# A change to a kernel

A Trainium2 kernel in raw Bass. Each change is traced through the code before it is run; then its result is given, and at the end why.

## The inputs

The reference program's inputs, by name, type and shape:

~~~text
x: float32 [16, 128, 144]
cond_1152: float32 [16, 144]
L0_cond_w_qkv: float32 [144, 432]
L0_cond_b_qkv: float32 [432]
L0_cond_w_proj: float32 [144, 144]
L0_cond_b_proj: float32 [144]
L0_cond_w_fc1: float32 [144, 576]
L0_cond_b_fc1: float32 [576]
L0_cond_w_fc2: float32 [576, 144]
L0_cond_b_fc2: float32 [144]
L0_cond_w_ada: float32 [144, 864]
L0_cond_b_ada: float32 [864]
~~~

## The kernel

This version passes the check below. Parts that the changes do not touch are left out, as marked.

~~~python
from contextlib import ExitStack
import numpy as np
import concourse.bass as bass
from concourse import mybir
F32 = mybir.dt.float32
BF16 = mybir.dt.bfloat16
ACT = mybir.ActivationFunctionType
ALU = mybir.AluOpType
AX = mybir.AxisListType
B, N, D, H = 16, 128, 144, 16
HD = D // H
HID = 4 * D
P = 128
EPS = 1e-6
SCALE = float(HD) ** -0.5
LEFT = D - P
PARTS = 3
SPLIT_ROWS = 6 * LEFT
LROWS = SPLIT_ROWS + PARTS
GB = 2
GT = GB * N
GROUPS = B // GB
FIRST = 2 * GB
LOADS = [(0, 2), (2, 4), (4, 6), (6, 8), (8, 12), (12, 16)]
CROWS, CBIAS = 80, 64
WROWS = 112
FEW = LEFT + 1
WARM = 4
QUADS = 4
TILE = 32
PACK = 3
MROW = PACK * HD
RING = 3
VRING = 3
SLOT = 11
VSTEP = QUADS * TILE + SLOT
VCOLS = QUADS * VSTEP
HCH = [(0, 128), (128, 128), (256, 128), (384, 96), (480, 96)]
NCH = len(HCH)
C_K, C_B, C_Q, C_V, C_P, C_F = 0, 128, 256, 384, 384 + D, 384 + 2 * D
WCOLS = C_F + HID
SETS = [(C_K, C_Q), (C_Q, C_P), (C_P, C_F), (C_F, WCOLS)]
KEYS, QUERIES, PROJ, HIDDEN = range(4)
PART_STEPS = [(KEYS, 0), (QUERIES, 0), (KEYS, 1), (QUERIES, 1), (PROJ, 0), (PROJ, 1), (HIDDEN, 0), (HIDDEN, 1)]
def build(nc, x, cond, w_main, w_left, w_few, w_fc2, w_ada, masks, out):
    ctx = ExitStack()
    with ctx:
        def sb(name, shape, dt=F32):
            return ctx.enter_context(nc.sbuf_tensor(name, shape, dt))
        def sem(name):
            return ctx.enter_context(nc.semaphore(name))
        lower = ctx.enter_context(nc.psum_tensor("lower", [P, 4, 512], F32))
        upper = ctx.enter_context(nc.psum_tensor("upper", [P, 4, 512], F32))
        def bank(i):
            return (lower, upper)[i // 4][:, i % 4, :]
        left_d = nc.dram_tensor("left_d", [2, B, 2 * LEFT], F32, kind="Internal").ap()
        gate_d = nc.dram_tensor("gate_d", [B, 2 * D], F32, kind="Internal").ap()
# ... lines 58 to 60 left out
        epsilon = sb("epsilon", [P, GB])
        mhalf = sb("mhalf", [P, 4])
        warm = sb("warm", [P, P], BF16)
        few = sb("few", [P, 2 + PACK + 3])
# ... lines 65 to 115 left out
        pr = sb("pr", [P, 2, D])
        first_gelu = sb("first_gelu", [P, 1])
        hg = sb("hg", [P, 2, NCH, GT])
        fr = sb("fr", [P, 2, GB, D])
# ... lines 120 to 142 left out
        p1_done, max_ready, nmt_done, qa_ready = sem("p1_done"), sem("max_ready"), sem("nmt_done"), sem("qa_ready")
        p2_done, ex_ready, pv_done, ot_copied = sem("p2_done"), sem("ex_ready"), sem("pv_done"), sem("ot_copied")
        tr_done, rd_ready, at_ready = sem("tr_done"), sem("rd_ready"), sem("at_ready")
        alt_step, alt_ready, att_done, att_copied = sem("alt_step"), sem("alt_ready"), sem("att_done"), sem("att_copied")
# ... lines 147 to 156 left out
        LAST_UNIT = 15
        def hidden_bank(g, c):
            if g == 0:
                return bank(5)[:, (c % 2) * GT:(c % 2 + 1) * GT]
            if g == 1:
                return (bank(6), bank(1)[:, GT:2 * GT], bank(2), bank(3), bank(5))[c]
            return bank(2 + c % 4)
        def early_chunks(u):
            return u - (B - 4) if B - 4 <= u < B - 2 else None
        def maxima_bank(b):
            return bank(3)[:, 2 * N:3 * N] if b == 0 else bank(0 if b == 1 else 6)[:, 0:N]
        def is_batch(b):
            return 0 <= b < B
        def k_group(u):
            return u // 2 + 2 if u % 2 == 0 and 0 <= u // 2 + 2 < GROUPS else None
        def q_group(u):
            return u // 2 + 2 if u % 2 == 1 and 0 <= u // 2 + 2 < GROUPS else None
        def turn_group(u):
            return (u + 5) // 2 if u % 2 == 1 and (u + 5) // 2 < GROUPS + 2 else None
        def tok(b):
            return slice((b % GB) * N, (b % GB + 1) * N)
        def rows(j):
            return slice(TILE * j, TILE * (j + 1))
        def slots(r):
            v = vp[:, r, :].rearrange("p (j w) -> p j w", w=VSTEP)[:, :, 0:QUADS * TILE]
            return v.rearrange("p j (a x) -> p a j x", x=TILE)
        @block.sync
        def _(sp):
            def x_load(i):
                lo, hi = LOADS[i]
                sp.dma_start(xs[:, lo:hi, :], x_tok[:, lo:hi, :]).then_inc(x_in[i], 16)
            def left_rows_load(n, lo, hi):
                sp.dma_start(wlf[:, lo:hi], w_left[:, lo:hi]).then_inc(wl_in[n], 16)
            def left_rows_out(f):
                sp.wait_ge(rows_ready, 2 * f + 2)
                sp.dma_start(left_d[f], left_r[:, 2 * f * LEFT:2 * (f + 1) * LEFT]).then_inc(left_out[f], 16)
            def left_rows_in(f):
                src = left_d[f]
                sp.wait_ge(left_out[f], 16)
                sp.dma_start(bl[f][:, :, :], bass.AP(tensor=src.tensor, offset=src.offset,
                             ap=[[0, P], [1, B * 2 * LEFT]])).then_inc(bl_in[f], 16)
# ... lines 198 to 221 left out
            def fourth_heads(g):
                p = g % RING
                sp.wait_ge(k_copied, g - 1)
                sp.dma_start(qt[2 * TILE:P, p, 1, :], kt[0:2 * TILE, p, 1, :]).then_inc(fourth_in, 16)
                for i in range(2):
                    for j in range(2):
                        src, dst = TILE * (2 + j) + HD * i, TILE * (2 * i + j) + HD * i
                        sp.dma_start(k4[dst:dst + HD, p, :], kt[src:src + HD, p, 1, :]).then_inc(fourth_in, 16)
            def gates_load(i, f, lo, hi):
                src = gate_d[lo:hi, f * D:(f + 1) * D]
                sp.dma_start(gates[:, lo:hi, f * D:(f + 1) * D], bass.AP(tensor=src.tensor, offset=src.offset,
                             ap=[[0, P], [2 * D, hi - lo], [1, D]])).then_inc(gates_in[i], 16)
# ... lines 234 to 257 left out
        def _(pool):
# ... lines 259 to 262 left out
            for m in (ident, ident_b):
                nc.gpsimd.affine_select(out=m[:, :], in_=m[:, :], compare_op=ALU.not_equal, fill=1.0, base=0,
                                        pattern=[[-1, P]], channel_multiplier=1).then_inc(consts, 1)
            nc.gpsimd.memset(mhalf[:, :], -0.5).then_inc(ones_set, 1)
            nc.gpsimd.memset(vp[:, :, :].rearrange("p r w -> p (r w)"), 0.0).then_inc(slots_set, 1)
            pool.wait_ge(silu_step, 2)
# ... lines 269 to 271 left out
            for b in range(GB):
                pool.wait_ge(ve_first, b + 1)
                nc.gpsimd.tensor_tensor(rs[:, b:b + 1], ve[:, b:b + 1], mhalf[:, 0:1], ALU.pow).then_inc(rs_first, 1)
            nc.gpsimd.memset(zeros[:, :], 0.0).then_inc(ones_set, 1)
            nc.gpsimd.memset(epsilon[:, :], EPS).then_inc(ones_set, 1)
# ... lines 277 to 283 left out
            def normalise_first(g):
                for b in range(g * GB, (g + 1) * GB):
                    pool.wait_ge(rs_ready, g)
                    ins = nc.gpsimd.tensor_scalar(xn[:, g, b % GB, :], xs[:, b, :], mv[:, b, 0:1], rs[:, b:b + 1],
                                                  ALU.subtract, ALU.mult)
                ins.then_inc(xn_ready, 1)
            def rstd(g):
                c = slice(g * GB, (g + 1) * GB)
                pool.wait_ge(ve_ready, g)
                nc.gpsimd.tensor_tensor(rs[:, c], ve[:, c], mhalf[:, 0:GB], ALU.pow).then_inc(rs_ready, 1)
            def weight_adds(step):
                n, part = PART_STEPS[step]
                lo, hi = SETS[n]
                pool.wait_ge(w_cast, step + 1)
                nc.gpsimd.tensor_tensor((wlr, wl)[part][:, lo:hi], wlt[:, lo:hi], (wlf[0:LROWS], wlr)[part][:, lo:hi],
                                        ALU.add).then_inc((w_rest, wl_ready)[part], 1)
            def left_parts(G):
# ... lines 301 to 303 left out
                L = lt[:, p, :, 0:SPLIT_ROWS].rearrange("p b (r w) -> p b r w", w=LEFT)
                a1 = L[:, :, 0]
                def times(v, r):
                    return v[:, :, None, :].to_broadcast([P, GB, r, LEFT])
# ... lines 308 to 319 left out
            def mask_keys(g):
                p = g % RING
                pool.wait_ge(k_copied, g - 1)
                nc.gpsimd.tensor_tensor(km[:, p, :, :], kt[:, p, 0:1, :].to_broadcast([P, PACK, GT]),
                                        few[:, 2:2 + PACK, None].to_broadcast([P, PACK, GT]), ALU.mult).then_inc(km_ready, 1)
# ... lines 325 to 338 left out
            def residual(n):
                pool.wait_ge(pr_ready, n + 1)
                nc.gpsimd.tensor_tensor(x1[:, n, :], pr[:, n % 2, :], xs[:, n, :], ALU.add).then_inc(x1_ready, 1)
            def rstd2(g):
                c = slice(g * GB, (g + 1) * GB)
                pool.wait_ge(mv2_ready, GB * (g + 1))
                nc.gpsimd.tensor_tensor(ve2[:, c], mv2[:, c, 1], epsilon[:, :], ALU.add).then_inc(ve2_ready, 1)
                pool.wait_ge(ve2_ready, g + 1)
                nc.gpsimd.tensor_tensor(rs2[:, c], ve2[:, c], mhalf[:, 0:GB], ALU.pow).then_inc(rs2_ready, 1)
            rstd(1)
            normalise_first(1)
# ... lines 350 to 356 left out
            for u in range(0, LAST_UNIT + 1):
# ... lines 358 to 363 left out
                if k_group(u) is not None:
                    mask_keys(k_group(u))
                if u >= 2 and turn_group(u + 1) is not None:
                    left_parts(turn_group(u + 1))
                if u >= B - 2:
                    left_parts(GROUPS + 2 + u - (B - 2))
                rows_first = (u % 2 == 0 or u == 3) and 2 <= u < B - 2
                if rows_first:
                    alt_parts(u)
                if u == 0:
                    weight_adds(3)
                if u < 4:
                    weight_adds(4 + u)
                if is_batch(u - 2):
                    residual(u - 2)
                if u in (1, 3, 5, 7):
                    rstd((u + 7) // 2)
                if u in (8, 10, 12, 14):
                    rstd2((u - 8) // 2)
                if not rows_first and u < B - 1:
                    alt_parts(u)
            def residual2(g, p):
                for b in range(GB):
                    pool.wait_ge(fr_ready, GB * g + b + 1)
                    if g >= 2:
                        pool.wait_ge(y_out[p], 16 * (g // 2))
                    nc.gpsimd.tensor_tensor(yo[:, p, b], fr[:, p, b], x1[:, g * GB + b, :], ALU.add).then_inc(y_ready, 1)
            for g in range(GROUPS - 1):
                if g == 0:
                    alt_parts(B - 1)
                    residual(B - 2)
                if g == 1:
                    residual(B - 1)
                if g + 4 < GROUPS:
                    rstd2(g + 4)
                    left_parts(GROUPS + g + 4)
                residual2(g, g % 2)
        @block.scalar
        def _(act):
            act.dma_start(xs[:, 0:GB, :], x_tok[:, 0:GB, :]).then_inc(x_in[0], 16)
            act.wait_ge(cond_in, 16)
            nc.scalar.activation(ce[:, :], cs[:, :], ACT.Exp, scale=-1.0).then_inc(silu_exp, 1)
            act.wait_ge(ada_done, 1)
            for q in range(2):
                nc.scalar.activation(mod[:, q, :], bank(2 + q)[:, 0:B], ACT.Copy, bias=float(q)).then_inc(mod_ready, 1)
            for q in range(2):
                nc.scalar.activation(modl[:, q, :], bank(2 + q)[0:LEFT, B:2 * B], ACT.Copy, bias=float(q)).then_inc(mod_ready, 1)
            def left_rows_copy(f, src):
                act.wait_ge((ada_done, gates_done)[f], (2, 1)[f])
                for q in range(2):
                    c = (2 * f + q) * LEFT
                    nc.scalar.activation(left_r[:, c:c + LEFT], src[:, q * LEFT:(q + 1) * LEFT], ACT.Copy, bias=float(q))\
                        .then_inc(rows_ready, 1)
            def weight_casts(step):
                n, part = PART_STEPS[step]
                lo, hi = SETS[n]
                if part == 0:
                    act.wait_ge(wl_in[max(n - 1, 0)], 16)
                    act.wait_ge(few_in, 16)
                else:
                    act.wait_ge(w_rest, n + 1)
                nc.scalar.activation(wlt[:, lo:hi], (wlf[0:LROWS], wlr)[part][:, lo:hi], ACT.Copy,
                                     scale=few[0:LROWS, part:part + 1]).then_inc(w_cast, 1)
            def modulate(G, src):
                ph, g, p = G // GROUPS, G % GROUPS, G % RING
                act.wait_ge(xt_done, G + 1)
                for b in range(GB):
                    s = g * GB + b
                    nc.scalar.activation(ht[:, p, b * N:(b + 1) * N], src[:, b * N:(b + 1) * N], ACT.Identity,
                                         bias=mod[:, 2 * ph, s:s + 1],
                                         scale=mod[:, 2 * ph + 1, s:s + 1]).then_inc(ht_ready, 1)
            def modulate_first(b, src):
                act.wait_ge((xt_first, xt_done)[b], 1)
                nc.scalar.activation(ht[:, 0, tok(b)], src, ACT.Identity, bias=mod[:, 0, b:b + 1],
                                     scale=mod[:, 1, b:b + 1]).then_inc(ht_ready, 1)
            def left_first(G, src):
                for b in range(G * GB, (G + 1) * GB):
                    nc.scalar.activation(hlf[0:LEFT, b * N:(b + 1) * N], src[:, tok(b)], ACT.Identity,
                                         bias=modl[:, 0, b:b + 1], scale=modl[:, 1, b:b + 1]).then_inc(hlf_ready, 1)
            def left_copy(G):
                nc.scalar.activation(hl[:, G % RING, :], bank(1)[0:LROWS, GT:GT + GT // 2].bitcast(BF16),
                                     ACT.Copy).then_inc(hl_ready, 1)
            def exponents(b):
                for i in range(2):
                    act.wait_ge(p2_done, QUADS * b + 2 * i + 2)
                    nc.scalar.activation(ex[:, b % 2, 2 * i:2 * i + 2, :], lower[:, 2 * i:2 * i + 2, :], ACT.Exp,
                                         scale=SCALE).then_inc(ex_ready, 1)
            def result_copy(b):
                act.wait_ge(pv_done, b + 1)
                nc.scalar.activation(ot[:, b % 2, :], bank(4)[:, 0:2 * N], ACT.Copy).then_inc(ot_copied, 1)
            def both_copy(p, t, src, keys):
                for i in range(2):
                    half = slice(2 * TILE * i, 2 * TILE * (i + 1))
                    mm = nc.scalar.activation(qt[half, p, 1, t], src[0:2 * TILE], ACT.Copy)
                    if keys:
                        mm = nc.scalar.activation(k4[half, p, t], src[2 * TILE:4 * TILE], ACT.Copy,
                                                  scale=few[2 * TILE:4 * TILE, 2 + PACK + i:3 + PACK + i])
                return mm
            def keys_copy(g):
                act.wait_ge(b_done, g)
                if g == 1:
                    both_copy(g % RING, slice(0, GT), bank(5)[:, 0:GT], False).then_inc(both_copied, 1)
                else:
                    nc.scalar.activation(kt[:, g % RING, :, :].rearrange("p h t -> p (h t)"), bank(5), ACT.Copy)\
                        .then_inc(k_copied, 1)
                    nc.scalar.activation(qt[0:2 * TILE, g % RING, 1, :], bank(5)[0:2 * TILE, GT:2 * GT], ACT.Copy)\
                        .then_inc(both_copied, 1)
            def queries_copy(g):
                act.wait_ge(q_done, g)
                nc.scalar.activation(qt[:, g % RING, 0, :], bank(6 if g == 1 else 5)[:, 0:GT], ACT.Copy).then_inc(q_copied, 1)
            def attended_copy(b):
                act.wait_ge(att_done, b + 1)
                nc.scalar.activation(att[:, b % 2, :], bank(0)[:, 0:N], ACT.Copy).then_inc(att_copied, 1)
                nc.scalar.activation(atl[:, b % 2, :], bank(0)[0:LROWS, N:N + N // 2].bitcast(BF16), ACT.Copy)\
                    .then_inc(att_copied, 1)
            def first_queries(b, src):
                act.wait_ge(q0_done, b + 1)
                nc.scalar.activation(qt[:, 0, 0, tok(b)], src, ACT.Copy).then_inc(q0_copied, 1)
            def first_both(b, src):
                act.wait_ge(b0_done, b + 1)
                both_copy(0, tok(b), src, b == 1).then_inc(both0_copied, 1)
            def gelu(g, c):
                m = HCH[c][1]
                src = hg[0:m, 0, c, :] if g == 0 and c < 4 else hidden_bank(g, c)[0:m, 0:GT]
                act.wait_ge(f1_done, NCH * g + c + 1)
                if g >= 2:
                    act.wait_ge(f2_done, GB * (g - 1))
                nc.scalar.activation(hg[0:m, g % 2, c, :], src, ACT.Gelu_apprx_tanh).then_inc(g_ready, 1)
            act.wait_ge(mod_ready, 4)
            modulate_first(0, bank(1)[:, 0:N])
            left_rows_copy(0, bank(0)[0:B, 448:448 + 2 * LEFT])
            modulate_first(1, bank(2)[:, 0:N])
            act.wait_ge(few_in, 16)
            first_queries(0, bank(7)[:, 0:N])
            first_both(0, bank(6)[:, 0:N])
            first_both(1, bank(6)[:, 0:N])
            first_queries(1, bank(7)[:, 0:N])
            modulate(1, bank(0))
            act.wait_ge(hlf_zero, 2)
            left_first(1, bank(0)[0:LEFT, GT:2 * GT])
            act.wait_ge(gates_done, 1)
            nc.scalar.activation(gate_r[:, :], bank(1)[0:B, 0:2 * D], ACT.Copy).then_inc(gates_copied, 1)
            left_rows_copy(1, bank(1)[0:B, 416:416 + 2 * LEFT])
            weight_casts(0)
            weight_casts(1)
            exponents(0)
            keys_copy(1)
            queries_copy(1)
            modulate(2, bank(1))
            left_copy(2)
            weight_casts(2)
            for u in range(0, LAST_UNIT + 1):
                if is_batch(u + 1):
                    exponents(u + 1)
                if u == B - 1:
                    act.wait_ge(raw_copied, 2)
                    for c in range(NCH):
                        gelu(0, c)
                if is_batch(u):
                    result_copy(u)
                if k_group(u) is not None:
                    keys_copy(k_group(u))
                if q_group(u) is not None:
                    queries_copy(q_group(u))
                if early_chunks(u) is not None:
                    c = 2 * early_chunks(u)
                    act.wait_ge(f1_done, c + 2)
                    nc.scalar.activation(hg[:, 0, c:c + 2, :].rearrange("p c t -> p (c t)"), bank(5),
                                         ACT.Copy).then_inc(raw_copied, 1)
                if u == 1:
                    act.wait_ge(f1_mod_done, 1)
                    for q in range(2):
                        nc.scalar.activation(mod[:, 2 + q, :], bank(7)[:, q * B:(q + 1) * B], ACT.Copy, bias=float(q))\
                            .then_inc(mod_ready, 1)
                    act.wait_ge(mod_ready, 6)
                if is_batch(u - 1):
                    attended_copy(u - 1)
                G = turn_group(u)
                if G is not None:
                    modulate(G, bank(1))
                if u == 0:
                    weight_casts(3)
                if u < 4:
                    weight_casts(4 + u)
                if u == B - 2:
                    nc.scalar.activation(first_gelu[:, :], mhalf[:, 0:1], ACT.Gelu_apprx_tanh)
            for g in range(1, GROUPS):
                for c in range(NCH):
                    gelu(g, c)
                    if g == 1 and c == 1:
                        modulate(GROUPS + 2, bank(0))
                    if g == 1 and c == 3:
                        attended_copy(B - 1)
                    if c == (4 if g == 1 else 2) and g + 2 < GROUPS:
                        modulate(GROUPS + g + 2, bank(0))
        @block.vector
        def _(dve):
            nc.vector.memset(warm[:, :], 1.0).then_inc(warm_set, 1)
            nc.vector.memset(ct[CBIAS:CBIAS + 1, 1, :], 1.0).then_inc(silu_ready, 1)
            nc.vector.memset(hlf[:, :], 0.0).then_inc(hlf_zero, 1)
            dve.wait_ge(hlf_zero, 1)
            nc.vector.memset(hlf[0:2 * LEFT, :], 1.0).then_inc(hlf_zero, 1)
            dve.wait_ge(silu_exp, 1)
            nc.vector.tensor_scalar(cr[:, :, :], ce[:, :, :], 1.0, None, ALU.add).then_inc(silu_step, 1)
            dve.wait_ge(silu_step, 1)
            nc.vector.reciprocal(ce[:, :, :], cr[:, :, :]).then_inc(silu_step, 1)
            def sums(g):
                dve.wait_ge(x_in[min(g, 4 + (g - 4) // 2)], 16)
                for b in range(g * GB, (g + 1) * GB):
                    nc.vector.bn_stats(st[:, b, :], xs[:, b, :]).then_inc(stat_step, 1)
            def statistics(g):
                lo, hi = g * GB, (g + 1) * GB
                if g > 2 and g != 5:
                    sums(g)
                for b in range(lo, hi):
                    dve.wait_ge(stat_step, b + 1)
                    nc.vector.bn_aggr(mv[:, b, :], st[:, b, :]).then_inc(mv_ready, 1)
                dve.wait_ge(mv_ready, hi)
                nc.vector.tensor_scalar(ve[:, lo:hi], mv[:, lo:hi, 1], EPS, None, ALU.add).then_inc(ve_ready, 1)
            dve.wait_ge(x_in[0], 16)
            for b in range(GB):
                nc.vector.bn_stats(st[:, b, :], xs[:, b, :]).then_inc(stat_step, 1)
                dve.wait_ge(stat_step, b + 1)
                nc.vector.bn_aggr(mv[:, b, :], st[:, b, :]).then_inc(mv_ready, 1)
                dve.wait_ge(mv_ready, b + 1)
                nc.vector.tensor_scalar(ve[:, b:b + 1], mv[:, b, 1:2], EPS, None, ALU.add).then_inc(ve_first, 1)
            def normalise(G):
                ph, g, p = G // GROUPS, G % GROUPS, G % RING
                if G >= RING:
                    dve.wait_ge(xt_done, G - RING + 1)
                for b in range(GB):
                    s = g * GB + b
                    src, stats, rstd = ((xs, mv, rs), (x1, mv2, rs2))[ph]
                    ins = nc.vector.tensor_scalar(xn[:, p, b, :], src[:, s, :], stats[:, s, 0:1], rstd[:, s:s + 1],
                                                  ALU.subtract, ALU.mult)
                ins.then_inc(xn_ready, 1)
            for b in range(GB):
                dve.wait_ge(rs_first, b + 1)
                nc.vector.tensor_scalar(xn[:, 0, b, :], xs[:, b, :], mv[:, b, 0:1], rs[:, b:b + 1],
                                        ALU.subtract, ALU.mult).then_inc((xn_first, xn_ready)[b], 1)
            dve.wait_ge(hlf_zero, 2)
            dve.wait_ge(mod_ready, 4)
            for b in range(GB):
                if b == 1:
                    sums(1)
                dve.wait_ge((xt_first, xt_done)[b], 1)
                nc.vector.tensor_scalar(hlf[0:LEFT, b * N:(b + 1) * N], bank(4 - b)[0:LEFT, 0:N],
                                        modl[:, 1, b:b + 1], modl[:, 0, b:b + 1], ALU.mult, ALU.add).then_inc(hlf_ready, 1)
            def mask_first(b, keys):
                dve.wait_ge(k0_done, b + 1)
                nc.vector.tensor_tensor(km[:, 0, :, tok(b)], keys[:, None, 0:N].to_broadcast([P, PACK, N]),
                                        few[:, 2:2 + PACK, None].to_broadcast([P, PACK, N]), ALU.mult).then_inc(km0_ready, 1)
            def keys_first(n, t, src):
                dve.wait_ge((b0_done, b_done)[n], 1)
                for i in range(2):
                    half = slice(2 * TILE * i, 2 * TILE * (i + 1))
                    ins = nc.vector.tensor_scalar(k4[half, n, t], src[2 * TILE:4 * TILE],
                                                  few[2 * TILE:4 * TILE, 2 + PACK + i:3 + PACK + i], None, ALU.mult)
                ins.then_inc(fourth_keys, 1)
# ... lines 623 to 627 left out
            def row_maxima(b, behind=(None, None)):
                r, src = b % 2, lower if b == 0 else upper
                for j in range(2):
                    dve.wait_ge(p1_done, QUADS * b + j + 1)
# ... lines 632 to 640 left out
            def add_maxima(b):
                dve.wait_ge(nmt_done, b + 1)
                if b // GB >= 2:
                    dve.wait_ge(fourth_in, 5 * 16 * (b // GB - 1))
                nc.vector.tensor_tensor(qa[:, b % 2, :, :], qt[:, (b // GB) % RING, :, tok(b)],
                                        maxima_bank(b)[:, None, :].to_broadcast([P, 2, N]), ALU.add).then_inc(qa_ready, 1)
            def divide(b, src):
                v = src[:, 0:2 * N].rearrange("p (a w) -> p a w", a=4)[:, :, 0:4 * SLOT]
                v = v.rearrange("p a (j s) -> p a j s", s=SLOT)
                d = rd[:, b % 2, :].rearrange("p (a j) -> p a j", j=4)
                dve.wait_ge(tr_done, b + 1)
                nc.vector.reciprocal(d, v[:, :, :, HD]).then_inc(rd_ready, 1)
                dve.wait_ge(rd_ready, b + 1)
                nc.vector.tensor_tensor(at[:, b % 2, :].rearrange("p (a j d) -> p a j d", j=4, d=HD), v[:, :, :, 0:HD],
                                        d[:, :, :, None].to_broadcast([P, 4, 4, HD]), ALU.mult).then_inc(at_ready, 1)
            def values_copy(b):
                dve.wait_ge(v_done, b + 1)
                nc.vector.tensor_copy(slots(b % VRING)[:, :, :, 0:HD],
                                      bank(2)[:, 0:D].rearrange("p (a j d) -> p a j d", j=4, d=HD)).then_inc(v_copied, 1)
            def gate(b):
                dve.wait_ge(proj_done, b + 1)
                if b >= 2:
                    dve.wait_ge(x1_ready, b - 1)
                nc.vector.tensor_tensor(pr[:, b % 2, :], bank(7)[:, 0:D], gates[:, b, 0:D], ALU.mult).then_inc(pr_ready, 1)
            def statistics2(g):
                for b in range(g * GB, (g + 1) * GB):
                    dve.wait_ge(x1_ready, b + 1)
                    nc.vector.bn_stats(st2[:, b, :], x1[:, b, :]).then_inc(st2_done, 1)
                dve.wait_ge(st2_done, GB * (g + 1))
                for b in range(g * GB, (g + 1) * GB):
                    nc.vector.bn_aggr(mv2[:, b, :], st2[:, b, :]).then_inc(mv2_ready, 1)
            def left_copy(G, part):
                dve.wait_ge(xt_done, G + 1)
                nc.vector.tensor_copy(hl[:, G % RING, :], part.bitcast(BF16)).then_inc(hl_ready, 1)
            dve.wait_ge(ones_set, 6)
            row_maxima(0, (None, lambda: mask_first(1, bank(5))))
            statistics(2)
            add_maxima(0)
            row_maxima(1)
            dve.wait_ge(k_done, 1)
            nc.vector.tensor_tensor(km[:, 1, :, :], bank(4)[:, None, 0:GT].to_broadcast([P, PACK, GT]),
                                    few[:, 2:2 + PACK, None].to_broadcast([P, PACK, GT]), ALU.mult).then_inc(km1_ready, 1)
            keys_first(1, slice(0, GT), bank(5)[:, 0:GT])
            add_maxima(1)
            dve.wait_ge(slots_set, 1 + VRING)
            statistics(3)
            values_copy(0)
            for u in range(0, LAST_UNIT + 1):
                if is_batch(u + 2):
                    row_maxima(u + 2)
                if u in (1, 5, 6):
                    statistics((u + 7) // 2 if u < 6 else 7)
                if u in (7, 9, 11, 13):
                    statistics2((u - 7) // 2)
                if u % 2 == 0 and u // 2 + 3 < GROUPS + 3:
                    G = u // 2 + 3
                    if G < GROUPS:
                        dve.wait_ge(rs_ready, G)
                    else:
                        dve.wait_ge(rs2_ready, G - GROUPS + 1)
                    normalise(G)
                if u == 2:
                    sums(5)
                if u == B - 1:
                    dve.wait_ge(rs2_ready, 4)
                    normalise(GROUPS + 3)
                if is_batch(u - 2):
                    if u in (2, 6):
                        dve.wait_ge(gates_in[(u - 2) // 4], 16)
                    gate(u - 2)
                if is_batch(u + 2):
                    add_maxima(u + 2)
                def left_over():
                    left_copy(turn_group(u), bank(2)[0:LROWS, GT:GT + GT // 2])
                if u == B - 3:
                    left_over()
                if is_batch(u) and u < B - 1:
                    divide(u, bank(3))
                if is_batch(u + 1):
                    values_copy(u + 1)
                if turn_group(u) is not None and u < B - 3:
                    left_over()
                if u == 0:
                    nc.vector.memset(hg[96:97, :, NCH - 1, :], 1.0).then_inc(set_by_dve, 1)
                if u == 2:
                    statistics(5)
            dve.wait_ge(gates_in[2], 16)
            def gate2(g, p, last=False):
                for b in range(GB):
                    dve.wait_ge(f2_done, GB * g + b + 1)
                    if g >= 2:
                        dve.wait_ge(y_ready, GB * (g - 1))
                    nc.vector.tensor_tensor(fr[:, p, b, :], bank(6 + b)[:, 0:D], gates[:, g * GB + b, D:2 * D],
                                            ALU.mult).then_inc(fr_ready, 1)
                    if last:
                        dve.wait_ge(fr_ready, GB * g + b + 1)
                        dve.wait_ge(y_out[p], 16 * (g // 2))
                        nc.vector.tensor_tensor(yo[:, p, b], fr[:, p, b], x1[:, g * GB + b, :],
                                                ALU.add).then_inc(last_ready, 1)
            for g in range(GROUPS):
                if g == 0:
                    divide(B - 1, bank(4)[:, GT:2 * GT])
                    gate(B - 2)
                if g == 1:
                    gate(B - 1)
                if g + 2 < GROUPS:
                    left_copy(GROUPS + g + 2, bank(1)[0:LROWS, 0:GT // 2])
                if g + 4 < GROUPS:
                    statistics2(g + 4)
                if g == 0:
                    gate2(g, g % 2)
                if g + 4 < GROUPS:
                    dve.wait_ge(rs2_ready, g + 5)
                    normalise(GROUPS + g + 4)
                if g > 0:
                    gate2(g, g % 2, g == GROUPS - 1)
        @block.tensor
        def _(pe):
            def keep_warm(n):
                for _ in range(n):
                    nc.tensor.matmul(bank(7), warm[:, :], warm[:, None, :].to_broadcast([P, WARM, P]), start=True, stop=True)
            def ada_product(dst, c0, m, transposed=True, cols=None):
                for c, n in ((0, CROWS), (1, CBIAS + 1)):
                    cond_t = ct[0:n, c, :]
                    w = wa[0:n, c, c0:c0 + m] if cols is None else wa[0:n, c, :].rearrange("p (q d) -> p q d", d=D)[cols]
                    mm = nc.tensor.matmul(dst, *((w, cond_t) if transposed else (cond_t, w)), start=(c == 0), stop=(c == 1))
                return mm
            pe.wait_ge(warm_set, 1)
            keep_warm(10)
            pe.wait_ge(silu_ready, 3)
            pe.wait_ge(wa_in[0], 16)
            for q in range(2):
                ada_product(bank(2 + q)[:, 0:B], q * D, P)
                mm = ada_product(bank(2 + q)[0:LEFT, B:2 * B], q * D + P, LEFT)
            mm.then_inc(ada_done, 1)
            def turn(G, main, part):
                p = G % RING
                pe.wait_ge(xn_ready, G + 1)
                for b in range(GB):
                    nc.tensor.transpose(main[:, b * N:(b + 1) * N], xn[:, p, b, 0:P], ident[:, :])
                pe.wait_ge(left_ready, 2 * (G - 1))
                for b in range(GB):
                    mm = nc.tensor.transpose(part[:, b * N:(b + 1) * N], lt[:, p, b, :], ident_b[:, :])
                mm.then_inc(xt_done, 1)
            def chunk(g, col, dst, signal):
                p, w = g % RING, slice(col, col + P)
                nc.tensor.matmul(dst, wm[:, w], ht[:, p, :], start=True, stop=False)
                nc.tensor.matmul(dst, wl[:, w], hl[:, p, :], start=False, stop=True).then_inc(signal, 1)
            def key_of(g, a, j, t):
                return km[rows(j), g % RING, a, t] if a < PACK else k4[rows(j), g % RING, t]
            def scores_q(b, fourth=None):
                g, t, first = b // GB, tok(b), 0 if b == 0 else 4
                for j in range(QUADS):
                    nc.tensor.matmul(bank(first + j)[:, 0:PACK * N].rearrange("p (a m) -> p a m", a=PACK),
                                     qt[rows(j), g % RING, 0, t], km[rows(j), g % RING, :, t], start=True, stop=True)
                if fourth:
                    fourth()
                if g >= 2 and b % GB == 0:
                    pe.wait_ge(fourth_in, 5 * 16 * (g - 1))
                for j in range(QUADS):
                    nc.tensor.matmul(bank(first + j)[:, PACK * N:4 * N], qt[rows(j), g % RING, 1, t],
                                     key_of(g, PACK, j, t), start=True, stop=True).then_inc(p1_done, 1)
            def scores_k(b):
                g, t = b // GB, tok(b)
                for a in range(4):
                    for j in range(QUADS):
                        mm = nc.tensor.matmul(bank(j)[:, a * N:(a + 1) * N], key_of(g, a, j, t),
                                              qa[rows(j), b % 2, a // PACK, :], start=True, stop=True)
                        if a == 3:
                            mm.then_inc(p2_done, 1)
            def values(b):
                for j in range(QUADS):
                    col = (4 * j if j < 3 else 13) * TILE
                    for a in range(4):
                        mm = nc.tensor.matmul(bank(4)[rows(a), (j // 3) * N:(j // 3 + 1) * N],
                                              vp[:, b % VRING, col + a * TILE:col + (a + 1) * TILE],
                                              ex[:, b % 2, j, a * N:(a + 1) * N],
                                              start=(j % 3 == 0), stop=(j >= 2))
                mm.then_inc(pv_done, 1)
            def project(b):
                nc.tensor.matmul(bank(7)[:, 0:D], att[:, b % 2, :], wm[:, C_P:C_F], start=True, stop=False)
                nc.tensor.matmul(bank(7)[:, 0:D], atl[:, b % 2, :], wl[:, C_P:C_F], start=False, stop=True)\
                    .then_inc(proj_done, 1)
            def turn_maxima(b):
                nc.tensor.transpose(maxima_bank(b), nm[:, b % 2, :], ident[:, :]).then_inc(nmt_done, 1)
            def turn_result(b, dst):
                v = dst[:, 0:2 * N].rearrange("p (a k w) -> p a k w", k=2, w=TILE)
                for k in range(2):
                    mm = nc.tensor.transpose(v[:, :, k], ot[:, b % 2, k * N:(k + 1) * N], ident[:, :])
                mm.then_inc(tr_done, 1)
            def turn_back(b):
                nc.tensor.transpose(bank(0)[:, 0:N], at[:, b % 2, 0:P], ident[:, :])
                nc.tensor.transpose(bank(0)[0:LROWS, N:N + N // 2].bitcast(BF16), alt[:, b % 2, :], ident_b[:, :])\
                    .then_inc(att_done, 1)
            def value_rows(b):
                t, p = tok(b), (b // GB) % RING
                left, w = (hlf[:, b * N:(b + 1) * N], wf[:, C_V:C_P]) if b < FIRST else (hl[:, p, t], wl[:, C_V:C_P])
                nc.tensor.matmul(bank(2)[:, 0:D], ht[:, p, t], wm[:, C_V:C_P], start=True, stop=False)
                nc.tensor.matmul(bank(2)[:, 0:D], left, w, start=False, stop=True).then_inc(v_done, 1)
            def after_maxima(u, n):
                if is_batch(u + 2):
                    pe.wait_ge(max_ready, 3 * (u + 2) + n)
            def after_exponents(u, n):
                if is_batch(u + 1):
                    pe.wait_ge(ex_ready, 2 * (u + 1) + n)
            def first_chunk(lo, hi, col, dst, signal):
                w, p, t = slice(col, col + P), lo // GB, slice(lo % GB * N, lo % GB * N + (hi - lo) * N)
                nc.tensor.matmul(dst, wm[:, w], ht[:, p, t], start=True, stop=False)
                nc.tensor.matmul(dst, wf[:, w], hlf[:, lo * N:hi * N], start=False, stop=True).then_inc(signal, 1)
            def hidden(g, c):
                p = (GROUPS + g) % RING
                h0, m = HCH[c]
                w = slice(C_F + h0, C_F + h0 + m)
                dst = hidden_bank(g, c)[0:m, 0:GT]
                nc.tensor.matmul(dst, wm[:, w], ht[:, p, :], start=True, stop=False)
                nc.tensor.matmul(dst, wl[:, w], hl[:, p, :], start=False, stop=True).then_inc(f1_done, 1)
# ... lines 857 to 876 left out
            def fourth_of_first():
                pe.wait_ge(both0_copied, 1)
                pe.wait_ge(fourth_keys, 1)
# ... lines 880 to 915 left out
            pe.wait_ge(max_ready, 6)
            pe.wait_ge(ex_ready, 1)
            turn_maxima(1)
            first_chunk(2, 4, C_Q, bank(6)[:, 0:GT], q_done)
            pe.wait_ge(ones_set, 6)
            pe.wait_ge(ex_ready, 2)
            turn(2, bank(1)[:, 0:GT], bank(1)[0:LROWS, GT:GT + GT // 2].bitcast(BF16))
            value_rows(0)
            for u in range(0, LAST_UNIT + 1):
                if is_batch(u + 2):
                    b = u + 2
                    if b % GB == 0:
                        pe.wait_ge(q_copied, b // GB)
                        if b // GB == 1:
                            pe.wait_ge(km1_ready, 1)
                            pe.wait_ge(both_copied, 1)
                            pe.wait_ge(fourth_keys, 2)
                        else:
                            pe.wait_ge(km_ready, b // GB - 1)
                    elif k_group(u - 1) is not None:
                        pe.wait_ge(both_copied, k_group(u - 1))
                    if early_chunks(u - 1) is not None:
                        pe.wait_ge(raw_copied, early_chunks(u - 1) + 1)
                    elif q_group(u - 1) is None and k_group(u - 1) is None and is_batch(u - 1):
                        pe.wait_ge(ot_copied, u)
                    if u == 2:
# ... lines 942 to 945 left out
                if u == B - 2:
# ... lines 947 to 949 left out
                    hidden(0, 4)
                if is_batch(u + 1):
                    b = u + 1
                    if u >= B - 2:
                        pe.wait_ge(qa_ready, b + 1)
                    if u < 2:
                        pe.wait_ge(ex_ready, 2 * b)
                    pe.wait_ge(v_copied, b)
                    if is_batch(u - 2):
                        pe.wait_ge(att_copied, 2 * (u - 1))
                    if turn_group(u - 1) is not None:
                        pe.wait_ge(ht_ready, GB * (turn_group(u - 1) + 1))
                        pe.wait_ge(hl_ready, turn_group(u - 1) - 1)
                    scores_k(b)
                if is_batch(u):
                    if u == B - 1:
                        pe.wait_ge(ex_ready, 2 * (u + 1))
                        pe.wait_ge(v_copied, u + 1)
                    after_maxima(u, 1)
                    values(u)
                if k_group(u) is not None:
                    g = k_group(u)
                    if u == 0:
                        pe.wait_ge(wl_ready, 1)
                        pe.wait_ge(ht_ready, GB * (g + 1))
                        pe.wait_ge(hl_ready, g - 1)
                    after_maxima(u, 2)
                    chunk(g, C_K, bank(5)[:, 0:GT], k_done)
                    chunk(g, C_B, bank(5)[:, GT:2 * GT], b_done)
                if q_group(u) is not None:
                    g = q_group(u)
                    after_maxima(u, 2)
                    if u == 1:
                        pe.wait_ge(wl_ready, 2)
                    chunk(g, C_Q, bank(5)[:, 0:GT], q_done)
                if early_chunks(u) is not None:
                    if early_chunks(u) == 0:
                        pe.wait_ge(wh_in, 16)
                        pe.wait_ge(wl_ready, 4)
                        pe.wait_ge(ht_ready, GB * (GROUPS + 1))
                        pe.wait_ge(hl_ready, GROUPS - 1)
                    after_maxima(u, 2)
                    for i in range(2):
                        hidden(0, 2 * early_chunks(u) + i)
                if u == 1:
                    after_maxima(u, 3)
                    for q in range(2):
                        mm = ada_product(bank(7)[:, q * B:(q + 1) * B], (3 + q) * D, P)
                    mm.then_inc(f1_mod_done, 1)
                if is_batch(u - 2):
                    if u == 2:
                        pe.wait_ge(wp_in, 16)
                        pe.wait_ge(wl_ready, 3)
                    if u > B - 2:
                        pe.wait_ge(att_copied, 2 * (u - 1))
                        pe.wait_ge(pr_ready, u - 2)
                def turned_back():
                    pe.wait_ge(alt_ready, 2 * u)
                    after_exponents(u, 1)
                    if u > B - 2:
                        pe.wait_ge(att_copied, 2 * (u - 1))
                    turn_back(u - 1)
                if is_batch(u - 2):
                    after_maxima(u, 3)
                    project(u - 2)
                if is_batch(u + 2):
                    after_maxima(u, 3)
                    turn_maxima(u + 2)
                if turn_group(u) is not None:
                    after_exponents(u, 2)
                    turn(turn_group(u), bank(1)[:, 0:GT], bank(2)[0:LROWS, GT:GT + GT // 2].bitcast(BF16))
                    if is_batch(u - 1):
                        turned_back()
                if u == B - 2:
                    hidden(1, 0)
                if is_batch(u) and u < B - 1:
                    pe.wait_ge(ot_copied, u + 1)
                    turn_result(u, bank(3))
                if turn_group(u) is None and is_batch(u - 1):
                    turned_back()
                if is_batch(u + 1):
                    if u == B - 3:
                        pe.wait_ge(hl_ready, turn_group(u) - 1)
                    value_rows(u + 1)
                if u == B - 2:
                    pe.wait_ge(ex_ready, 2 * B)
                    hidden(1, 1)
            hidden(1, 2)
            pe.wait_ge(at_ready, B - 1)
            hidden(1, 3)
            pe.wait_ge(w2_in, 48)
            for g in range(GROUPS):
                def next_hidden(c):
                    if c < 4:
                        pe.wait_ge(g_ready, NCH * g if c == 0 else NCH * (g - 1) + c + 1)
                    else:
                        pe.wait_ge(g_ready, NCH * g + 1 if g > 1 else NCH)
                    hidden(g, c)
                def turn_ahead():
                    pe.wait_ge(ht_ready, GB * (GROUPS + g + 2))
                    pe.wait_ge(hl_ready, GROUPS + g)
                    turn(GROUPS + g + 2, bank(0)[:, 0:GT], bank(1)[0:LROWS, 0:GT // 2].bitcast(BF16))
                if g == 0:
                    pe.wait_ge(ot_copied, B)
                    turn_result(B - 1, bank(4)[:, GT:2 * GT])
                    pe.wait_ge(att_copied, 2 * (B - 1))
                    pe.wait_ge(pr_ready, B - 2)
                    project(B - 2)
                    pe.wait_ge(g_ready, NCH + 2)
                    turn_ahead()
                elif g == 1:
                    next_hidden(4)
                    pe.wait_ge(att_copied, 2 * B)
                    pe.wait_ge(fr_ready, GB)
                    project(B - 1)
                    turn_ahead()
                else:
                    pe.wait_ge(ht_ready, GB * (GROUPS + g + 1))
                    pe.wait_ge(hl_ready, GROUPS + g - 1)
                    for c in range(NCH):
                        next_hidden(c)
                        if c == 2 and g < GROUPS - 2:
                            turn_ahead()
                for b in range(GB):
                    if g == 0:
                        if b == 1:
                            pe.wait_ge(at_ready, B)
                            pe.wait_ge(alt_ready, 2 * B)
                            pe.wait_ge(ht_ready, GB * (GROUPS + 3))
                            turn_back(B - 1)
                            pe.wait_ge(pr_ready, B - 1)
                    else:
                        pe.wait_ge(fr_ready, GB * (g - 1) + b + 1)
                    if g == 1 and b == 1:
                        pe.wait_ge(pr_ready, B)
                    for c, (_, m) in enumerate(HCH):
                        n = m + (c == NCH - 1)
                        if b == 0:
                            pe.wait_ge(g_ready, NCH * g + (NCH if g == 0 else c) + 1)
                        mm = nc.tensor.matmul(bank(6 + b)[:, 0:D], hg[0:n, g % 2, c, b * N:(b + 1) * N],
                                              w2[0:n, c, :], start=(c == 0), stop=(c == NCH - 1))
                    mm.then_inc(f2_done, 1)
def masks_of():
    part = np.array([n for m in range(PARTS) for n in range(PARTS - m) for _ in range(LEFT)] + list(range(PARTS)))
    m = np.zeros((P, 2 + PACK + 3), np.float32)
    for i in range(PARTS - 1):
        m[0:LROWS, i] = -(part > i).astype(np.float32)
    tiles = m.reshape(QUADS, TILE, -1)
    for a in range(PACK):
        tiles[:, a * HD:(a + 1) * HD, 2 + a] = 1.0
# ... lines 1100 to 1105 left out
def in_tiles(w, ones):
    t = np.zeros((D + 1, QUADS, TILE), np.float32)
    last = np.zeros((D + 1, 2, TILE), np.float32)
    by_head = w.reshape(D + 1, 4, QUADS, HD)
    for a in range(PACK):
        t[:, :, a * HD:(a + 1) * HD] = by_head[:, a]
    for i in range(2):
        last[:, :, i * HD:(i + 1) * HD] = by_head[:, PACK, 2 * i:2 * i + 2]
    if ones:
        t[D, :, MROW:MROW + PACK] = 1.0
        last[D, :, MROW + PACK] = 1.0
    return t.reshape(D + 1, P), last.reshape(D + 1, 2 * TILE)
def kernel(x, cond_1152, L0_cond_w_qkv, L0_cond_b_qkv, L0_cond_w_proj, L0_cond_b_proj, L0_cond_w_fc1,
# ... lines 1119 to 1121 left out
    def with_bias(w, b):
        return np.concatenate([np.asarray(w), np.asarray(b)[None]], axis=0)
    def in_blocks(w):
        t = np.zeros((2, CROWS, w.shape[1]), np.float32)
        t[0] = w[0:CROWS]
        t[1, 0:len(w) - CROWS] = w[CROWS:]
        return t.transpose(1, 0, 2)
# ... lines 1129 to 1133 left out
    left[0:SPLIT_ROWS] = np.tile(w_all[P:D], (6, 1))
# ... lines 1135 to 1149 left out
    args = [nc.dram_tensor(k, a.shape, mybir.dt.from_np(a.dtype), kind="ExternalInput").ap() for k, a in arrays.items()]
    args.append(nc.dram_tensor("out_x", (B, N, D), F32, kind="ExternalOutput").ap())
# ... lines 1152 to 1155 left out
~~~

## The check

Each version is built for the chip and then run in the instruction-level simulator with its race detector on. The run must end, and the outputs must be finite and agree with the reference within bounds. A version can fail by a data race, a semaphore race, a deadlock, NaN or inf, wrong values, a read of memory that it has not written, or a refusal by the build. The simulator fills memory that was never written with NaN and refuses most reads of bytes that still belong to an earlier tile.

## Change 1, to the kernel above

~~~diff
--- before.py
+++ after.py
@@ -443,8 +443,8 @@
             def left_copy(G):
                 nc.scalar.activation(hl[:, G % RING, :], bank(1)[0:LROWS, GT:GT + GT // 2].bitcast(BF16),
                                      ACT.Copy).then_inc(hl_ready, 1)
-            def exponents(b):
-                for i in range(2):
+            def exponents(b, halves=(0, 1)):
+                for i in halves:
                     act.wait_ge(p2_done, QUADS * b + 2 * i + 2)
                     nc.scalar.activation(ex[:, b % 2, 2 * i:2 * i + 2, :], lower[:, 2 * i:2 * i + 2, :], ACT.Exp,
                                          scale=SCALE).then_inc(ex_ready, 1)
@@ -513,14 +513,23 @@
             left_copy(2)
             weight_casts(2)
             for u in range(0, LAST_UNIT + 1):
-                if is_batch(u + 1):
-                    exponents(u + 1)
-                if u == B - 1:
+                if u == B - 2:
+                    exponents(u + 1, (0,))
+                    result_copy(u)
+                    exponents(u + 1, (1,))
+                    nc.scalar.activation(first_gelu[:, :], mhalf[:, 0:1], ACT.Gelu_apprx_tanh)
+                elif u == B - 1:
                     act.wait_ge(raw_copied, 2)
                     for c in range(NCH):
+                        if c == 2:
+                            result_copy(u)
+                            attended_copy(u - 1)
                         gelu(0, c)
-                if is_batch(u):
-                    result_copy(u)
+                else:
+                    if is_batch(u + 1):
+                        exponents(u + 1)
+                    if is_batch(u):
+                        result_copy(u)
                 if k_group(u) is not None:
                     keys_copy(k_group(u))
                 if q_group(u) is not None:
@@ -536,7 +545,7 @@
                         nc.scalar.activation(mod[:, 2 + q, :], bank(7)[:, q * B:(q + 1) * B], ACT.Copy, bias=float(q))\
                             .then_inc(mod_ready, 1)
                     act.wait_ge(mod_ready, 6)
-                if is_batch(u - 1):
+                if is_batch(u - 1) and u != B - 1:
                     attended_copy(u - 1)
                 G = turn_group(u)
                 if G is not None:
@@ -545,8 +554,6 @@
                     weight_casts(3)
                 if u < 4:
                     weight_casts(4 + u)
-                if u == B - 2:
-                    nc.scalar.activation(first_gelu[:, :], mhalf[:, 0:1], ACT.Gelu_apprx_tanh)
             for g in range(1, GROUPS):
                 for c in range(NCH):
                     gelu(g, c)
@@ -715,7 +722,7 @@
                 if u == B - 3:
                     left_over()
                 if is_batch(u) and u < B - 1:
-                    divide(u, bank(3))
+                    divide(u, bank(3) if u < B - 2 else bank(4)[:, GT:2 * GT])
                 if is_batch(u + 1):
                     values_copy(u + 1)
                 if turn_group(u) is not None and u < B - 3:
@@ -1024,15 +1031,16 @@
                     hidden(1, 0)
                 if is_batch(u) and u < B - 1:
                     pe.wait_ge(ot_copied, u + 1)
-                    turn_result(u, bank(3))
+                    turn_result(u, bank(3) if u < B - 2 else bank(4)[:, GT:2 * GT])
                 if turn_group(u) is None and is_batch(u - 1):
                     turned_back()
                 if is_batch(u + 1):
                     if u == B - 3:
                         pe.wait_ge(hl_ready, turn_group(u) - 1)
+                    if u == B - 2:
+                        pe.wait_ge(ex_ready, 2 * B)
                     value_rows(u + 1)
                 if u == B - 2:
-                    pe.wait_ge(ex_ready, 2 * B)
                     hidden(1, 1)
             hidden(1, 2)
             pe.wait_ge(at_ready, B - 1)
~~~

### Trace

1. The hunks, in order.
 - `exponents(b, halves)` takes a subset of halves. It touches `lower` banks 0-3, `ex`, `p2_done` and `ex_ready`.
 - The ACT loop at u=14 becomes `exponents(15,(0,))`, `result_copy(14)`, `exponents(15,(1,))`, `first_gelu`. At u=15, `result_copy(15)` and `attended_copy(14)` go between `gelu(0,1)` and `gelu(0,2)`. Other trips keep their order.
 - `attended_copy(u - 1)` is skipped at u=15 in its old place.
 - The old `first_gelu` place is removed.
 - DVE `divide(14)` reads `bank(4)[:, GT:2*GT]` instead of bank 3.
 - PE `turn_result(14)` writes the same half bank. The wait `ex_ready >= 32` moves ahead of `value_rows(15)`.

2. Counts. ex_ready rises by two per batch, so `exponents(15,(0,))` brings 31 and `(1,)` brings 32. ot_copied is 15 after `result_copy(14)` and 16 after `result_copy(15)`. att_copied is 28 after `attended_copy(13)` and 30 after `attended_copy(14)`. Each copy still occurs once: u=14 keeps `attended_copy(13)` in the old place (14 != 15), and u=15 does 14 inside the gelu loop. For u=0..13 the else branch gives the old sequence.

3. PE at u=14, in order: `hidden(0,4)` in bank 5; `scores_k(15)` in banks 0-3 after qa_ready 16, v_copied 15 and att_copied 26; `values(14)` in bank 4; `project(12)`; `hidden(1,0)` in bank 6; wait ot_copied 15; `turn_result(14)`; wait alt_ready 28 and ex_ready 31; `turn_back(13)` in bank 0; wait ex_ready 32; `value_rows(15)` in bank 2; `hidden(1,1)` in bank 1. Lines 942-945 and 947-949 are left out but unchanged.

4. ot_copied 15 used to imply ex_ready 32. Which PE writes lived on that? `turn_result(14)` in bank 3 did, and it now goes to bank 4. `turn_back(13)` writes bank 0, read by the first half only; `after_exponents(u, 1)` asks 2*15+1 = 31. `value_rows(15)` writes bank 2, read by the second half; the moved wait of 32 stands before it. `hidden(1,1)` in bank 1 and `hidden(1,3)` in bank 3 come later still. `hidden(1,0)` in bank 6 precedes the ot_copied wait in both versions, and its old contents, the maxima of 15, were consumed before qa_ready 16.

5. Bank 4 at the write. Columns 256:512 are the target; `values(14)` filled 0:256 and `result_copy(14)` reads 0:256. Could PE write while ACT reads the bank? `pe.wait_ge(ot_copied, u + 1)` is 15, attached to that very copy, so the read is finished. Older readers of bank 4's scores are in `row_maxima(15)`, whose body is partly left out; `qa_ready` 16, waited before `scores_k(15)`, follows its maxima through `turn_maxima(15)` and `add_maxima(15)`. The width 2N = 256 fits the half bank, and `divide(15)` takes the same view shape.

6. Bank 4 after the write. DVE `divide(14)` reads it twice: the reciprocal after tr_done 15, then the multiply after rd_ready 15. The next PE write there is `values(15)` at u=15, in the same bank though in columns 0:256, so a bank collision is the question. Before it stand `pe.wait_ge(ex_ready, 32)` and `pe.wait_ge(v_copied, u + 1)` = 16. v_copied 16 comes from `values_copy(15)`, placed after `divide(14)` on DVE. The Trainium skill, VectorE page, calls that queue strict FIFO and says a following op does not start until the pipe has emptied. Its warning is about a following op reading fresh SBUF results; here the earlier op's PSUM reads matter, and these precede the increment. The collision closes.

7. The later half-bank write, `turn_result(15, bank(4)[:, GT:2*GT])`, needs `divide(14)` finished: `pe.wait_ge(at_ready, B - 1)` = 15 stands before `hidden(1,3)`. `values(15)` issues start=True in bank 4 and clears bits there. The PSUM page of the Trainium skill says bits only are cleared, not data, and a transpose result has nothing to accumulate. By then DVE has read it anyway.

8. Does DVE reading bank 4 meet an ACT read? `result_copy(14)` ends before `turn_result(14)` starts, hence before tr_done 15. `result_copy(15)` waits pv_done 16, after `values(15)`, after `divide(14)`.

9. SBUF reuse under earlier copies. `result_copy(14)` writes `ot[:, 0]`, last read by `turn_result(12)` in PE trip 12; pv_done 15 comes from trip 14, and the Trainium skill has matmuls complete in program order. `result_copy(15)` writes `ot[:, 1]`, last read by `turn_result(13)`, before pv_done 16. `exponents(15,(1,))` writes half of `ex[:, 1]`, last read by `values(13)`; pv_done 14 was met by `result_copy(13)`. `attended_copy(14)` writes slot 0 of `att` and `atl`, read by `project(12)` in trip 14, before att_done 15.

10. Deadlock at u=14. ACT waits p2_done 62, then pv_done 15; PE reaches `scores_k(15)` and `values(14)` with no wait on ex_ready 32 or ot_copied 15 in printed lines. Then ACT waits p2_done 64, already issued by PE. `attended_copy(13)` waits att_done 14, from `turn_back(13)`, needing 31 and alt_ready 28. `alt_parts` is left out; its batch 13 work was possible before and no producer moved behind it.

11. Deadlock at u=15. ACT does gelus 0 and 1, then waits pv_done 16. PE's `values(15)` needs ex_ready 32 (given) and v_copied 16, which needs DVE through `divide(14)` and `value_rows(15)`; neither needs a gelu. Then att_done 15: PE waits att_copied 28 (given in trip 14), pr_ready 13 (`gate(12)` in DVE trip 14) and alt_ready 30. Pool trip 14 has `left_parts(10)`, `residual(12)`, `rstd2(3)`, `alt_parts(14)`. Printed inputs are pr_ready and mv2_ready from DVE; no g_ready appears. `left_parts` and `alt_parts` bodies are unseen in part. PE asks for g_ready only after trip 15.

12. Does an earlier ot_copied 16 or att_copied 30 release PE ahead of unfinished gelus? Bank 5, read by `gelu(0,4)`, is next written by `hidden(1,4)`, behind `g_ready` 5. Banks 0 and 1 in `turn_ahead` sit behind att_copied 30 and g_ready 7. Bank 6 for fc2 waits g_ready 6; bank 7 waits pr_ready 15. `turn_back(15)` in bank 0 waits ht_ready 22, the reader of `turn_ahead`. Each has its own wait.

13. `first_gelu` reads `mhalf`, set long before, and writes a buffer nobody reads. No exponent follows it, so the moved table switch costs time only.

14. Weighing: no fault survives. The riskiest new access is `divide(14)` reading bank 4 while `values(15)` is next to write it, closed by `pe.wait_ge(v_copied, u + 1)`. The next is bank 2 under `exponents(15,(1,))`, closed by the moved ex_ready wait. The forecast is that the version passes.

Verdict before the run: it passes the check (chance of passing: 91 in 100).

### Result

The version passed the check.

## Why change 1 passed

A near version failed with a data race:

~~~text
PsumBankConflict: PSUM bank conflict (core 0): PE WRITE(lower) and the earlier Activation READ(lower) both use PSUM bank 2, partitions 0-31, and nothing orders them: the earlier instruction is Activation instruction #148 and engine PE is only synchronized with Activation instructions through #147.
Prior Instruction I-877 : ACT Activation wait:S[p2_done]>=64 out=[dt.float32@ex_set+3072:[[4096, 128], [1, 1024]]] in=[dt.float32@lower_set+1024:[[2048, 128], [1, 1024]], 0, 0.3333333333333333, 0] func=ActivationFunctionType.Exp  update:S[ex_ready]++1
[cut]
~~~

From that version to this one:

~~~diff
--- before.py
+++ after.py
@@ -1038,7 +1038,8 @@
                     if u == B - 3:
                         pe.wait_ge(hl_ready, turn_group(u) - 1)
+                    if u == B - 2:
+                        pe.wait_ge(ex_ready, 2 * B)
                     value_rows(u + 1)
                 if u == B - 2:
-                    pe.wait_ge(ex_ready, 2 * B)
                     hidden(1, 1)
             hidden(1, 2)
~~~

The easiest break was PSUM bank 2 in trip 14. Moving `result_copy(14)` between the halves of `exponents(15)` weakens PE's wait `ot_copied` >= 15: it used to imply `ex_ready` 32, and now it implies only 31. `after_exponents(u, 1)` before `turn_back(13)` also asks only 31, enough for bank 0. `value_rows(15)` writes bank 2, which the second half still reads, so `pe.wait_ge(ex_ready, 2 * B)` now stands before it.

The near version has that wait only before `hidden(1,1)`. Its message shows the Activation Exp with `S[p2_done]>=64`, reading `lower_set+1024`, which is banks 2 and 3, and writing the second half of slot 1 of `ex`: the second half of `exponents(15)`. PE is synchronized through #147, likely `result_copy(14)`, and #148 is that Exp. The PE writer is not named; it is likely `value_rows(15)`.

The deciding rule, from the message and the PSUM skill page, is that a PE write and an Activation read of one bank and quadrant must be ordered.

Bank 4 is held separately: `ot_copied` 15 precedes `turn_result(14)`, and `v_copied` 16, which follows `divide(14)` on the Vector queue, precedes `values(15)`.

On a chip. No chip run of this version is shown, and a pass in the simulator leaves that open.

The trace in hindsight. Step 4 decided it: it asked which PE writes relied on `ot_copied` 15 implying `ex_ready` 32, and closed bank 2 with the moved wait. No conclusion of a step is false here, but step 6 misquotes its source: the words strict FIFO stand on the TensorE and PSUM pages of the Trainium skill, not on the VectorE page, and the VectorE page adds that a next op that is not held starts earlier. The counts 31, 32, 62 and 64 recompute, as do `att_copied` 28 and 30, `g_ready` 5, 6 and 7, and `ht_ready` 22.

The pass settles for the checker the bank 4 collision doubt of step 6 and the deadlock doubts of steps 10 and 11. Step 5 leaned partly on the left-out body of `row_maxima`, and steps 10 and 11 on left-out `alt_parts` and `left_parts`. Step 14 ranked bank 4 above bank 2; the near run shows only that bank 2 fails without its moved line. Removing the bank 4 waits was not run.

To carry over. When a copy is moved ahead of part of an engine's earlier work, list every later write on the other engine that relied on the copy's semaphore to cover that work, and check that each bank still being read has its own wait before its first new write.
